# A change to a kernel

A Trainium2 kernel in Tile. Each change is traced through the code before it is run; then its result is given, and at the end why.

## The inputs

The reference program's inputs, by name, type and shape:

~~~text
x: float32 [64, 32, 256]
ctx_1024: float32 [64, 257, 256]
L0_xattn_Wq: float32 [256, 256]
L0_xattn_bq: float32 [256]
L0_xattn_Wk: float32 [256, 256]
L0_xattn_bk: float32 [256]
L0_xattn_Wv: float32 [256, 256]
L0_xattn_bv: float32 [256]
L0_xattn_Wo: float32 [256, 256]
L0_xattn_bo: float32 [256]
L0_attn_Wqkv: float32 [256, 768]
L0_attn_bqkv: float32 [768]
L0_attn_Wout: float32 [256, 256]
L0_attn_bout: float32 [256]
L0_attn_Wgate: float32 [256, 256]
L0_attn_bgate: float32 [256]
L0_attn_pos_bias: float32 [40, 16]
L0_ffn_w_gate: float32 [768, 256]
L0_ffn_w_up: float32 [768, 256]
L0_ffn_w_down: float32 [256, 768]
L1_xattn_Wq: float32 [256, 256]
L1_xattn_bq: float32 [256]
L1_xattn_Wk: float32 [256, 256]
L1_xattn_bk: float32 [256]
L1_xattn_Wv: float32 [256, 256]
L1_xattn_bv: float32 [256]
L1_xattn_Wo: float32 [256, 256]
L1_xattn_bo: float32 [256]
L1_attn_Wqkv: float32 [256, 768]
L1_attn_bqkv: float32 [768]
L1_attn_W1p: float32 [256, 64]
L1_attn_W2p: float32 [256, 64]
L1_attn_plucker_scale: float32 [16]
L1_attn_Wout: float32 [256, 256]
L1_attn_bout: float32 [256]
L1_ffn_w1_w: float32 [1024, 256]
L1_ffn_w1_s: float32 [1024]
L1_ffn_w2_w: float32 [1024, 256]
L1_ffn_w2_s: float32 [1024]
L1_ffn_h1_w: float32 [1024, 1024]
L1_ffn_h1_s: float32 [1024]
L1_ffn_h2_w: float32 [1024, 1024]
L1_ffn_h2_s: float32 [1024]
L1_ffn_w3_w: float32 [256, 1024]
L1_ffn_w3_s: float32 [256]
~~~

## The kernel

This version passes the check below. Parts that the changes do not touch are left out, as marked.

~~~python
from contextlib import ExitStack
import numpy as np
import concourse.bass as bass
import concourse.tile as tile
from concourse import bass_isa, mybir
from concourse._compat import with_exitstack
from concourse.masks import make_identity
F32 = mybir.dt.float32
F32R = mybir.dt.float32r
I32 = mybir.dt.int32
I16 = mybir.dt.int16
AF = mybir.ActivationFunctionType
ALU = mybir.AluOpType
AX = mybir.AxisListType
PSUM = bass.MemoryType.PSUM
B, L, D, S = 64, 32, 256, 257
H, HD = 16, 16
NT = B * L
P = 128
NTILE = NT // P
NST = NTILE // 4
ST = 4 * P
SK = S - 1
F0 = 768
F1 = 1024
NEG = -1.0e30
MAGIC = 12582912.0
QMAX = 32767.0
EPS = 1e-5
_COLS = {}
_n = 0
for _name, _w in (
    ("x0_bq", 2), ("x0_bk", 2), ("a0_bq", 2), ("a0_bk", 2), ("a0_bg", 2),
    ("x1_bq", 2), ("x1_bk", 2), ("a1_bq", 2), ("a1_bk", 2), ("plk", 1),
    ("w1_s", 8), ("w2_s", 8), ("h1_s", 8), ("h2_s", 8),
# ... lines 36 to 38 left out
NCOL = _n
_ROWS = {n: i for i, n in enumerate(
    ("x0_bv", "x0_bo", "a0_bv", "a0_bo", "x1_bv", "x1_bo", "a1_bv", "a1_bo", "w3_s"))}
NROW = len(_ROWS)
F1_W = (("f1_w1", 2, F1), ("f1_w2", 2, F1), ("f1_h1", 8, F1), ("f1_h2", 8, F1), ("f1_w3", 8, D))
M_H8, M_H16, M_CAUSAL, M_BATCH, M_J = 0, 8, 24, 56, 60
NMASK = M_J + 96
def bc(ap, axis, n):
    a = ap.unsqueeze(axis)
    shape = list(a.shape)
    shape[axis] = n
    return a.to_broadcast(shape)
@with_exitstack
def tile_perceiver(ctx: ExitStack, tc: tile.TileContext, d: dict, out: bass.AP):
    nc = tc.nc
    const = ctx.enter_context(tc.tile_pool(name="const", bufs=1))
    small = ctx.enter_context(tc.tile_pool(name="small", bufs=3))
    ps = {}
    def psum_plan(stack, **bufs):
        ps.clear()
        for tag, n in bufs.items():
            ps[tag] = stack.enter_context(
                tc.tile_pool(name=f"ps_{tag}", bufs=n, space=PSUM, reuse_waits="tile")
            )
    def bank(tag):
        tag = tag if tag in ps else "mm"
        return ps[tag].tile([P, 512], F32, tag=tag, name=tag)
    def mm_bank(i):
        return bank("mm") if i % 2 == 0 or "sc" not in ps else bank("sc")
    x = const.tile([P, NTILE, D], F32, tag="x", name="x")
    x_view = d["x"].rearrange("(t p) e -> p t e", p=P)
    for st in range(NST):
        nc.sync.dma_start(x[:, 4 * st : 4 * st + 4, :], x_view[:, 4 * st : 4 * st + 4, :])
    cols = const.tile([P, NCOL], F32, tag="cols", name="cols")
    nc.scalar.dma_start(cols, d["cols"])
    masks = const.tile([P, NMASK], F32, tag="masks", name="masks")
    nc.scalar.dma_start(masks, d["masks"])
    w3_s = const.tile([P, D], F32, tag="w3_s", name="w3_s")
# ... lines 77 to 80 left out
    rowp = upto_f1.enter_context(tc.tile_pool(name="rowp", bufs=1))
    rows = rowp.tile([P, NROW, D], F32, tag="rows", name="rows")
# ... lines 83 to 86 left out
    posb = posp.enter_context(tc.tile_pool(name="posp", bufs=1, side="right")).tile([P, H, L], F32, tag="posb", name="posb")
    nc.scalar.dma_start(posb.rearrange("p h s -> p (h s)"), d["posb"])
    ident = const.tile([P, P], F32, tag="ident", name="ident")
    make_identity(nc, ident)
    eps = const.tile([P, 1], F32, tag="eps", name="eps")
    nc.gpsimd.memset(eps, EPS)
    def col(name, i=0):
        a = _COLS[name][0] + i
        return cols[:, a : a + 1]
    def row(name):
        return rows[:, _ROWS[name], :]
    h8 = masks[:, M_H8 : M_H8 + 8]
# ... lines 99 to 102 left out
    posb2 = rowp.tile([P, 2, 2, 2, 4, L], F32, tag="posb2", name="posb2")
    posr = posb.rearrange("p (m r h) s -> p m r h s", m=2, r=2)
    for i2 in range(2):
        for m in range(2):
            for r in range(2):
                nc.vector.tensor_tensor(posb2[:, r, i2, m], posr[:, m, r], bc(causal, 1, 4), ALU.add)
    posb2 = posb2.rearrange("p r i m h s -> p (r i m h) s")
    posp.close()
    mask0 = bc(causal, 1, 32)
    h4 = const.tile([P, 4], F32, tag="h4", name="h4")
    nc.vector.tensor_tensor(h4, h8[:, 0:4], h8[:, 4:8], ALU.add)
    bias_of_head = {}
    for _b in ("x0_bk", "a0_bk", "a1_bk"):
        bh = const.tile([P, 2, 4], F32, tag=f"bh_{_b}", name=f"bh_{_b}")
        c0 = _COLS[_b][0]
        nc.vector.tensor_tensor(bh, bc(cols[:, c0 : c0 + 2], 2, 4), bc(h4, 1, 2), ALU.mult)
        bias_of_head[_b] = bh
    half_bg = const.tile([P, 2], F32, tag="half_bg", name="half_bg")
    a = _COLS["a0_bg"][0]
    nc.vector.tensor_scalar(half_bg, cols[:, a : a + 2], 0.5, None, ALU.mult)
    def load_w(pool, name, n, kt=2):
        w = pool.tile([P, kt, n], F32, tag=name, name=name)
        nc.sync.dma_start(w, d[name].rearrange("(k p) n -> p k n", p=P))
        return w
    def ln_stats(t0, n, tag):
        st6 = small.tile([P, n, 6], F32, tag=f"st6{tag}", name="st6", bufs=1)
        mv = small.tile([P, n, 2], F32, tag=f"mv{tag}", name="mv", bufs=2)
        for i in range(n):
            nc.vector.bn_stats(st6[:, i, :], x[:, t0 + i, :])
            nc.vector.bn_aggr(mv[:, i, :], st6[:, i, :])
        std = small.tile([P, n], F32, tag=f"std{tag}", name="std", bufs=1)
        nc.scalar.activation(std, mv[:, :, 1], AF.Sqrt, bias=eps)
        rstd = small.tile([P, n], F32, tag=f"rstd{tag}", name="rstd", bufs=2)
        nc.vector.reciprocal(rstd, std)
        return mv, rstd
    def ln_transposed(pool, t0, stats, i0, dst):
        mv, rstd = stats
        xns = []
        for i in range(4):
            xn = pool.tile([P, D], F32, tag="xn", name="xn", bufs=3)
            nc.vector.tensor_scalar(
                xn, x[:, t0 + i, :], mv[:, i0 + i, 0:1], rstd[:, i0 + i : i0 + i + 1],
                ALU.subtract, ALU.mult,
            )
            xns.append(xn)
        for k in range(2):
            pt = bank("tr" if "tr" in ps else "mm")
            for i in range(4):
                nc.tensor.transpose(
                    pt[:, i * P : (i + 1) * P], xns[i][:, k * P : (k + 1) * P], ident
                )
            nc.scalar.copy(dst[:, k, :], pt)
    def proj_T(w, c0, src, i):
        pm = mm_bank(i)
        for k in range(2):
            nc.tensor.matmul(
                pm, lhsT=w[:, k, c0 : c0 + P], rhs=src[:, k, :], start=(k == 0), stop=(k == 1)
            )
        return pm
    def proj_qk(pool, w, c0, src, bias, tag):
        o = pool.tile([P, 2, ST], F32, tag=tag, name=tag, bufs=2)
        for m in range(2):
            pm = proj_T(w, c0 + m * P, src, m)
            nc.scalar.activation(o[:, m, :], pm, AF.Identity, bias=col(bias, m))
        return o
    def proj_k_spread(pool, w, c0, src, bias):
        kb = pool.tile([P, 2, 16, 4, L], F32, tag="kb", name="kb", bufs=2)
        bh = bias_of_head[bias]
        for m in range(2):
            pm = proj_T(w, c0 + m * P, src, 0)
            for h in range(4):
                nc.scalar.activation(
                    kb[:, m, :, h, :],
                    pm.rearrange("p (b l) -> p b l", l=L),
                    AF.Identity,
                    bias=bh[:, m, h : h + 1],
                    scale=h4[:, h : h + 1],
                )
        return kb
    def row2(pool, name):
        r2 = pool.tile([P, 2, D], F32, tag="row2", name="row2", bufs=1)
        nc.gpsimd.tensor_copy(r2, bc(row(name), 1, 2))
        return r2
    def proj_v(w, c0, src, r2, vz):
        for p2 in range(2):
            pm = bank("mm")
            for i2 in range(2):
                i = 2 * p2 + i2
                for k in range(2):
                    nc.tensor.matmul(
                        pm[:, i2 * D : (i2 + 1) * D],
                        lhsT=src[:, k, i * P : (i + 1) * P],
                        rhs=w[:, k, c0 : c0 + D],
                        start=(k == 0), stop=(k == 1),
                    )
            nc.vector.tensor_tensor(
                vz[:, 2 * p2 : 2 * p2 + 2].rearrange("p i q c e -> p (i q) c e")[:, :, 0:3:2, :],
                pm.rearrange("p (q c e) -> p q c e", c=2, e=HD),
                r2.rearrange("p i (q c e) -> p (i q) c e", c=2, e=HD),
                ALU.add,
            )
    def pair_scores(qT, kb, ip, extra=None):
        sc = ps["sc2"].tile([P, 2, 512], F32, tag="sc2", name="sc2")
        for i2 in range(2):
            i = 2 * ip + i2
            c0 = i2 * 256
            if extra is not None:
                lT, jbs = extra
                jb = jbs[i2].rearrange("p b (m r h) s -> p b r m (h s)", m=2, r=2)
                for b in range(4):
                    at = i * P + b * L
                    for r in range(2):
                        nc.tensor.matmul(
                            sc[b * L : (b + 1) * L, r, c0 : c0 + 256],
                            lhsT=lT[:, at : at + L],
                            rhs=jb[:, b, r],
                            start=True, stop=False,
                        )
            for m in range(2):
                for b in range(4):
                    at = i * P + b * L
                    for r in range(2):
                        rs = slice(64 * r, 64 * r + 64)
                        nc.tensor.matmul(
                            sc[b * L : (b + 1) * L, r, c0 + m * P : c0 + (m + 1) * P],
                            lhsT=qT[rs, m, at : at + L],
                            rhs=kb[rs, m, 4 * i + b].rearrange("p h s -> p (h s)"),
                            start=extra is None, stop=extra is None or m == 1,
                        )
        return sc
    def pair_weights(pool, sc, mask):
        sm = pool.tile([P, 32, L], F32, tag="sm", name="sm", bufs=2)
        nc.vector.tensor_tensor(
            sm, sc.rearrange("p r (x s) -> p (r x) s", s=L), mask, ALU.add
        )
        mx = small.tile([P, 32], F32, tag="mx", name="mx")
        nc.vector.tensor_reduce(mx, sm, AX.X, ALU.max)
        nc.vector.tensor_tensor(sm, sm, bc(mx, 2, L), ALU.subtract)
        pe = sm
        nc.scalar.activation(pe, sm, AF.Exp)
        yield
        sums = small.tile([P, 32], F32, tag="sums", name="sums")
        nc.vector.tensor_reduce(sums, pe, AX.X, ALU.add)
        rec = small.tile([P, 32], F32, tag="rec2", name="rec2")
        nc.vector.reciprocal(rec, sums)
        nc.vector.tensor_tensor(pe, pe, bc(rec, 2, L), ALU.mult)
        pt = pool.tile([P, 32, L], F32, tag="pt", name="pt", bufs=1)
        nc.vector.transpose(
            pt.rearrange("p x l -> p (x l)"), pe.rearrange("p x l -> p (x l)")
        )
        pb = pool.tile([P, 32, 4, L], F32, tag="pb", name="pb", bufs=2)
        for b in range(4):
            nc.scalar.activation(pb[:, :, b, :], pt, AF.Copy, scale=bmask[:, b : b + 1])
        return pb
    def pair_out(pool, t, ip, pb, vz, w, gate=None):
        po = bank("o")
        for i2 in range(2):
            for m in range(2):
                for h2 in range(2):
                    for j in range(4):
                        h8 = 2 * j + h2
                        nc.tensor.matmul(
                            po[32 * j : 32 * j + 32, i2 * 256 + m * P : i2 * 256 + (m + 1) * P],
                            lhsT=vz[:, 2 * ip + i2, 4 * m + j, h2 : h2 + 2, :].rearrange(
                                "p c e -> p (c e)"
                            ),
                            rhs=pb[:, (h8 // 4) * 16 + i2 * 8 + m * 4 + h8 % 4].rearrange(
                                "p b l -> p (b l)"
                            ),
                            start=(h2 == 0), stop=(h2 == 1),
                        )
        oT = pool.tile([P, 2, 2, P], F32, tag="oT2", name="oT2", bufs=2)
        if gate is None:
            nc.scalar.copy(oT, po.rearrange("p (i m n) -> p i m n", i=2, m=2))
        else:
            nc.vector.tensor_tensor(
                oT, po.rearrange("p (i m n) -> p i m n", i=2, m=2),
                gate.rearrange("p m (i n) -> p i m n", i=2), ALU.mult,
            )
        yield
        py = bank("o")
        for i2 in range(2):
            for m in range(2):
                nc.tensor.matmul(
                    py[:, i2 * D : (i2 + 1) * D], lhsT=oT[:, i2, m, :], rhs=w[:, m, :],
                    start=(m == 0), stop=(m == 1),
                )
        xs = x[:, t : t + 2, :]
        nc.vector.tensor_tensor(xs, py.rearrange("p (i e) -> p i e", i=2), xs, ALU.add)
    def pair(pool, st, ip, qT, kb, vz, mask, w, gate=None, extra=None):
        sc = pair_scores(qT, kb, ip, extra)
        pb = yield from pair_weights(pool, sc, mask)
        yield from pair_out(pool, 4 * st + 2 * ip, ip, pb, vz, w, gate)
    def pair_pipeline(prelude, pair_, aside=None):
        going = []
        def step():
            for gen in list(going):
                if next(gen, going) is going:
                    going.remove(gen)
        now = prelude(0)
        for st in range(NST):
            for ip in range(2):
                going.append(pair_(st, ip, now))
                step()
                if aside is not None:
                    next(aside, None)
                    next(aside, None)
                if ip == 0 and st + 1 < NST:
                    ahead = prelude(st + 1)
            now = ahead
        while going:
            step()
    def add_row(st, name):
        xs = x[:, 4 * st : 4 * st + 4, :]
        nc.gpsimd.tensor_tensor(xs, xs, bc(row(name), 1, 4), ALU.add)
    def value_tiles(pool):
        vzs = []
        for n in range(2):
            vz = pool.tile([P, 4, 8, 3, HD], F32, tag=f"vz{n}", name=f"vz{n}", bufs=1)
            nc.gpsimd.memset(vz, 0.0)
            vzs.append(vz)
        return vzs
    NF = F0 // P
    upto_x1 = ExitStack()
    w_f0 = upto_x1.enter_context(tc.tile_pool(name="w_f0", bufs=1, side="right"))
    wupT = w_f0.tile([P, 2, F0], F32, tag="wupT", name="wupT")
    wgtT = w_f0.tile([P, 2, F0], F32, tag="wgtT", name="wgtT")
    wdnT = w_f0.tile([P, NF, D], F32, tag="wdnT", name="wdnT")
    def dequantize(pool):
        for name, dst, no, ni in (
            ("f0_gt", wgtT, F0, D), ("f0_up", wupT, F0, D), ("f0_dn", wdnT, D, F0),
        ):
            a = no // P
            w = pool.tile([P, a, ni], F32, tag="w", name="w", bufs=1)
            nc.sync.dma_start(w, d[name].rearrange("(a p) i -> p a i", p=P))
            nb = a * ni // 32
            wb = w.rearrange("p a (n e) -> p (a n) e", e=32)
            yield
            s = pool.tile([P, nb], F32, tag="s", name="s", bufs=1)
            nc.vector.tensor_reduce(s, wb, AX.X, ALU.max, apply_absolute_value=True)
            nc.vector.tensor_scalar(s, s, 1.0 / 7.0, 1e-12, ALU.mult, ALU.max)
            rs = pool.tile([P, nb], F32, tag="rs", name="rs", bufs=1)
            nc.vector.reciprocal(rs, s)
            yield
            nc.vector.tensor_tensor(wb, wb, bc(rs, 2, 32), ALU.mult)
            nc.vector.tensor_scalar(w, w, MAGIC, MAGIC, ALU.add, ALU.subtract)
            yield
            nc.vector.tensor_tensor(wb, wb, bc(s, 2, 32), ALU.mult)
            flat = dst.rearrange("p k n -> p (k n)")
            blocks = [(k, j) for k in range(ni // P) for j in range(a)]
            for n0 in range(0, len(blocks), 4):
                yield
                pt = bank("mm")
                for n, (k, j) in enumerate(blocks[n0 : n0 + 4]):
                    nc.tensor.transpose(
                        pt[:, n * P : (n + 1) * P], w[:, j, k * P : (k + 1) * P], ident
                    )
                nc.scalar.copy(flat[:, n0 * P : (n0 + 4) * P], pt)
    with (
        ExitStack() as psx,
        tc.tile_pool(name="w_l0", bufs=1) as wp,
        tc.tile_pool(name="l0", bufs=1) as pool,
    ):
        psum_plan(psx, mm=2, o=2, sc2=2)
        dequantizing = dequantize(pool)
        x0_wk = load_w(wp, "x0_wk", D)
        c_view = d["ctx32T"].rearrange("(k p) n -> p k n", p=P)
        def load_c(st):
            if st < NST:
                cTs[st] = wp.tile([P, 2, ST], F32, tag="cT", name="cT", bufs=2)
                nc.sync.dma_start(cTs[st], c_view[:, :, st * ST : (st + 1) * ST])
        cTs = {}
        load_c(0)
        x0_wq = load_w(wp, "x0_wq", D)
        x0_wv = load_w(wp, "x0_wv", D)
        x0_wo = load_w(wp, "x0_wo", D)
        load_c(1)
        a0_wqkv = load_w(wp, "a0_wqkv", 3 * D)
        a0_wg = load_w(wp, "a0_wg", D)
        a0_wo = load_w(wp, "a0_wo", D)
        vzs = value_tiles(pool)
        stats = ln_stats(0, NTILE, "all")
        r2 = row2(pool, "x0_bv")
        def prelude_x0(st, r2=r2):
            xT = pool.tile([P, 2, ST], F32, tag="xT", name="xT", bufs=2)
            ln_transposed(pool, 4 * st, stats, 4 * st, xT)
            add_row(st, "x0_bo")
            cs = cTs[st]
            kb = proj_k_spread(pool, x0_wk, 0, cs, "x0_bk")
            qT = proj_qk(pool, x0_wq, 0, xT, "x0_bq", "qT")
            proj_v(x0_wv, 0, cs, r2, vzs[st % 2])
            load_c(st + 2)
            return kb, qT
        def pair_x0(st, ip, pre):
            kb, qT = pre
            return pair(pool, st, ip, qT, kb, vzs[st % 2], mask0, x0_wo)
        pair_pipeline(prelude_x0, pair_x0, dequantizing)
        r2 = row2(pool, "a0_bv")
        def prelude_a0(st, r2=r2):
            xT = pool.tile([P, 2, ST], F32, tag="xT", name="xT", bufs=2)
            ln_transposed(pool, 4 * st, ln_stats(4 * st, 4, "st"), 0, xT)
            add_row(st, "a0_bo")
            kb = proj_k_spread(pool, a0_wqkv, D, xT, "a0_bk")
            qT = proj_qk(pool, a0_wqkv, 0, xT, "a0_bq", "qT")
            gate = pool.tile([P, 2, ST], F32, tag="gate", name="gate", bufs=2)
            for m in range(2):
                pm = proj_T(a0_wg, m * P, xT, m)
                nc.scalar.activation(
                    gate[:, m, :], pm, AF.Tanh, bias=half_bg[:, m : m + 1], scale=0.5
                )
            nc.vector.tensor_scalar(gate, gate, 0.5, 0.5, ALU.mult, ALU.add)
            proj_v(a0_wqkv, 2 * D, xT, r2, vzs[st % 2])
            return kb, qT, gate
        def pair_a0(st, ip, pre):
            kb, qT, gate = pre
            return pair(
                pool, st, ip, qT, kb, vzs[st % 2], posb2, a0_wo,
                gate[:, :, ip * 2 * P : (ip + 1) * 2 * P],
            )
        pair_pipeline(prelude_a0, pair_a0, dequantizing)
        for _ in dequantizing:
            pass
    w_l1 = upto_f1.enter_context(tc.tile_pool(name="w_l1", bufs=1, reuse_waits="tile"))
    x1_wq = load_w(w_l1, "x1_wq", D)
    x1_wk = load_w(w_l1, "x1_wk", D)
    x1_wv = load_w(w_l1, "x1_wv", D)
    x1_wo = load_w(w_l1, "x1_wo", D)
    a1_wqkv = load_w(w_l1, "a1_wqkv", 3 * D)
    a1_wp = load_w(w_l1, "a1_wp", P)
    a1_wo = load_w(w_l1, "a1_wo", D)
    ps4 = ExitStack()
    psum_plan(ps4, pp=3, o=2)
    magic = const.tile([P, 1], F32, tag="magic", name="magic")
    nc.gpsimd.memset(magic, MAGIC)
    def wide():
        return ps["pp"].tile([P, 2, ST], F32, tag="pp", name="pp")
    def low(t):
        return t.bitcast(I16).rearrange("p (n two) -> p n two", two=2)[:, :, 0]
    def absmax(dst, src):
        nc.vector.tensor_reduce(dst, src, AX.X, ALU.max, apply_absolute_value=True)
    with tc.tile_pool(name="f0", bufs=1, reuse_waits="tile") as pool:
        def scale_of(mx, tag, pre=None):
            m1 = small.tile([P, 1], F32, tag="m1", name="m1")
            nc.vector.tensor_reduce(m1, mx, AX.X, ALU.max)
            m2 = small.tile([P, 1], F32, tag="m2", name="m2")
            nc.gpsimd.partition_all_reduce(m2, m1, P, bass_isa.ReduceOp.max)
            s = small.tile([P, 1], F32, tag=f"s{tag}", name="s", bufs=1)
            if pre is not None:
                nc.vector.tensor_tensor(m2, m2, pre, ALU.mult)
            nc.vector.tensor_scalar(s, m2, 1.0 / QMAX, 1e-12, ALU.mult, ALU.max)
            r = small.tile([P, 1], F32, tag=f"r{tag}", name="r", bufs=1)
            nc.vector.reciprocal(r, s)
            if pre is not None:
                nc.vector.tensor_tensor(r, r, pre, ALU.mult)
            return s, r
        xT = pool.tile([P, NST, 2, ST], F32, tag="xT", name="xT")
        mx = small.tile([P, NST], F32, tag="mx_x", name="mx_x", bufs=1)
        for st in range(NST):
            mv, rstd = ln_stats(4 * st, 4, "st")
            xns = []
            for i in range(4):
                xn = pool.tile([P, D], F32, tag="xn", name="xn", bufs=8)
                nc.vector.tensor_scalar(
                    xn, x[:, 4 * st + i, :], mv[:, i, 0:1], rstd[:, i : i + 1],
                    ALU.subtract, ALU.mult,
                )
                xns.append(xn)
            pt = wide()
            for k in range(2):
                for i in range(4):
                    nc.tensor.transpose(
                        pt[:, k, i * P : (i + 1) * P], xns[i][:, k * P : (k + 1) * P], ident
                    )
            nc.scalar.copy(xT[:, st], pt)
            absmax(mx[:, st : st + 1], pt.rearrange("p k n -> p (k n)"))
        sx, rx = scale_of(mx, "x")
        for st in range(NST):
            xs = xT[:, st].rearrange("p k n -> p (k n)")
            nc.vector.tensor_scalar(xs, xs, rx, MAGIC, ALU.mult, ALU.add)
            nc.vector.tensor_scalar(xs, xs, MAGIC, sx, ALU.subtract, ALU.mult)
        NC = 2 * NF
        u = pool.tile([P, NF, NT], F32, tag="u", name="u")
        g = pool.tile([P, NF, NT], F32, tag="g", name="g")
        def chunk(t, c):
            return t[:, c // 2, (c % 2) * 1024 : (c % 2 + 1) * 1024]
        def project(w, t, c, mx):
            m, n2 = c // 2, c % 2
            pm = wide()
            for i in range(2):
                for k in range(2):
                    nc.tensor.matmul(
                        pm[:, i, :], lhsT=w[:, k, m * P : (m + 1) * P],
                        rhs=xT[:, 2 * n2 + i, k, :], start=(k == 0), stop=(k == 1),
                    )
            pm = pm.rearrange("p i n -> p (i n)")
            nc.scalar.copy(chunk(t, c), pm)
            absmax(mx[:, c : c + 1], pm)
        mx = small.tile([P, NC], F32, tag="mx_g", name="mx", bufs=1)
        for c in range(NC):
            project(wgtT, g, c, mx)
        sg, rg = scale_of(mx, "g")
        mxu = small.tile([P, NC], F32, tag="mx_u", name="mx", bufs=1)
        mxh = small.tile([P, NC], F32, tag="mx_h", name="mx", bufs=1)
        for c in range(NC):
            project(wupT, u, c, mxu)
            gm = chunk(g, c)
            nc.scalar.activation(gm, gm, AF.Identity, bias=magic, scale=rg)
            sig = pool.tile([P, 1024], F32, tag="sig", name="sig", bufs=3)
            nc.scalar.activation(sig, low(gm), AF.Sigmoid, scale=sg)
            nc.vector.tensor_scalar(sig, sig, 192.0, 192.0 + 65535.0 / 65536.0, ALU.add, ALU.min)
            nc.vector.scalar_tensor_tensor(gm, sig, 192.0, low(gm), ALU.subtract, ALU.mult)
            absmax(mxh[:, c : c + 1], gm)
        su, ru = scale_of(mxu, "u")
        sh, rh = scale_of(mxh, "h", sg)
        mx = small.tile([P, NC], F32, tag="mx_o", name="mx", bufs=1)
        for c in range(NC):
            gm, um = chunk(g, c), chunk(u, c)
            nc.scalar.activation(um, um, AF.Identity, bias=magic, scale=ru)
            nc.scalar.activation(gm, gm, AF.Identity, bias=magic, scale=rh)
            nc.vector.tensor_tensor(um, low(gm), low(um), ALU.mult)
            absmax(mx[:, c : c + 1], um)
        shu = small.tile([P, 1], F32, tag="shu", name="shu", bufs=1)
        nc.vector.tensor_tensor(shu, sh, su, ALU.mult)
        so, ro = scale_of(mx, "o", shu)
        for n in range(NST):
            for m3 in range(2):
                um = u[:, 3 * m3 : 3 * m3 + 3, n * ST : (n + 1) * ST]
                if n == 0:
                    nc.vector.tensor_scalar(um, um, ro, MAGIC, ALU.mult, ALU.add)
                else:
                    nc.scalar.activation(um, um, AF.Identity, bias=magic, scale=ro)
                nc.vector.tensor_scalar(um, um, MAGIC, None, ALU.subtract)
            for t in range(4 * n, 4 * n + 4, 2):
                po = bank("o")
                for i in range(2):
                    for m in range(NF):
                        nc.tensor.matmul(
                            po[:, i * D : (i + 1) * D],
                            lhsT=u[:, m, (t + i) * P : (t + i + 1) * P], rhs=wdnT[:, m, :],
# ... lines 542 to 548 left out
    psum_plan(ps4, s4=1, mm=3, o=1)
    w_f1a = ctx.enter_context(tc.tile_pool(name="w_f1a", bufs=1, side="right", reuse_waits="tile"))
    f1_first = {}
    ctx_v = d["ctxT"].rearrange("(k p) b s -> p k b s", p=P)
    with tc.tile_pool(name="x1", bufs=1, reuse_waits="tile") as pool:
        bv2 = pool.tile([P, 2, D], F32, tag="bv2", name="bv2")
        nc.gpsimd.tensor_copy(bv2, bc(row("x1_bv"), 1, 2))
        h2m = pool.tile([P, 2], F32, tag="h2m", name="h2m")
        nc.vector.tensor_reduce(h2m, h8.rearrange("p (r h) -> p h r", h=2), AX.X, ALU.add)
        h2one = pool.tile([P, 2], F32, tag="h2one", name="h2one")
        nc.vector.tensor_scalar(h2one, h2m, 4.0, None, ALU.mult)
        cts = {}
        def load_ctx(b2):
            if b2 < B // 2:
                cts[b2] = pool.tile([P, 2, 2, S], F32, tag="ct", name="ct", bufs=4)
                for k in range(2):
                    nc.sync.dma_start(cts[b2][:, k], ctx_v[:, k, 2 * b2 : 2 * b2 + 2, :])
        for b2 in range(3):
            load_ctx(b2)
        lost = small.tile([P, 22], F32, tag="lost", name="lost", bufs=1)
        def check_weights():
            c = 0
            for name, kt, n in F1_W:
                v = d[name].rearrange("(k p) n -> p k n", p=P)
                step = F1 // n
                for k in range(0, kt, step):
                    w = pool.tile([P, step, n], F32, tag="wck", name="wck", bufs=2)
                    nc.sync.dma_start(w, v[:, k : k + step, :])
                    if kt == 2:
                        if name not in f1_first:
                            f1_first[name] = w_f1a.tile([P, kt, n], F32R, tag=name, name=name)
                        r = f1_first[name][:, k : k + step, :]
                    else:
                        r = pool.tile([P, step, n], F32R, tag="wckr", name="wckr", bufs=2)
# ... lines 583 to 591 left out
        def spread2(qT, i):
            qb = pool.tile([P, 2, 4, 2, L], F32, tag="qb", name="qb", bufs=2)
            for m in range(2):
                nc.vector.tensor_tensor(
                    qb[:, m],
                    bc(qT[:, m, i * P : (i + 1) * P].rearrange("p (b l) -> p b l", b=4), 2, 2),
                    bc(bc(h2m, 1, 4), 3, L),
                    ALU.mult,
                )
            return qb
        def last_values(t):
            cx = pool.tile([P, 2, 4, L], F32, tag="cx", name="cx", bufs=2)
# ... lines 604 to 612 left out
            vx = pool.tile([P, D], F32, tag="vx", name="vx", bufs=2)
            nc.vector.tensor_tensor(vx, pm[:, :D], row("x1_bv"), ALU.add)
            return vx
        def attend(b, qb):
            j = b % 4
            ct = cts[b // 2][:, :, b % 2, :]
            kb = pool.tile([P, 2, S], F32, tag="kb", name="kb", bufs=2)
# ... lines 620 to 627 left out
            vb = pool.tile([P, 2, D], F32, tag="vb", name="vb", bufs=3)
# ... lines 629 to 636 left out
            sc = ps["s4"].tile([P, 4, 512], F32, tag="s4", name="s4")
# ... lines 638 to 646 left out
            nm = small.tile([P, 4], F32, tag="nm", name="nm", bufs=3)
            nc.vector.tensor_reduce(nm, sc[:, :, :S], AX.X, ALU.max, negate=True)
            pe = pool.tile([P, 4, S], F32, tag="pe", name="pe", bufs=2)
            sums = small.tile([P, 4], F32, tag="sums4", name="sums", bufs=3)
# ... lines 651 to 655 left out
            rec = small.tile([P, 4], F32, tag="rec4", name="rec", bufs=3)
# ... lines 657 to 660 left out
        def weigh(b, pe, vb, po, px):
            j = b % 4
            pT = pool.tile([P, 2, 4, P], F32, tag="pT", name="pT", bufs=2)
# ... lines 664 to 687 left out
        def close(t, po, px, vx):
            tmp = pool.tile([P, H, HD], F32, tag="tmpx", name="tmpx", bufs=2)
# ... lines 690 to 693 left out
            o1 = pool.tile([P, 2, 4, L], F32, tag="o1", name="o1", bufs=2)
# ... lines 695 to 708 left out
            oT = pool.tile([P, 2, P], F32, tag="oT", name="oT", bufs=2)
# ... lines 710 to 720 left out
        def queries(st):
            xT = pool.tile([P, 2, ST], F32, tag="xT", name="xT", bufs=2)
            ln_transposed(pool, 4 * st, ln_stats(4 * st, 4, "st"), 0, xT)
            add_row(st, "x1_bo")
            return proj_qk(pool, x1_wq, 0, xT, "x1_bq", "qT")
        pending, closing = None, iter(())
        qT = queries(0)
        for t in range(NTILE):
            qb = spread2(qT, t % 4)
            po = None
            px = pool.tile([P, H], F32, tag="px", name="px", bufs=2)
# ... lines 732 to 756 left out
    with ExitStack() as psx, tc.tile_pool(name="a1", bufs=1, reuse_waits="tile") as pool:
        psum_plan(psx, mm=2, o=2, sc2=2)
        vzs = value_tiles(pool)
        NP = 4 * H
        def lines_of(st, xT):
            p1 = pool.tile([P, 4, 64], F32, tag="p1", name="p1")
            p2 = pool.tile([P, 4, 64], F32, tag="p2", name="p2")
# ... lines 764 to 775 left out
            ln = pool.tile([P, NP, 6], F32, tag="ln", name="ln")
            tmp = pool.tile([P, NP, 6], F32, tag="lt", name="lt")
# ... lines 778 to 788 left out
            ss = pool.tile([P, NP], F32, tag="ss", name="ss", bufs=2)
# ... lines 790 to 792 left out
            rn = pool.tile([P, NP], F32, tag="rn", name="rn", bufs=2)
# ... lines 794 to 799 left out
            lT = pool.tile([96, ST], F32, tag="lT", name="lT", bufs=2)
# ... lines 801 to 803 left out
            jT = pool.tile([96, ST], F32, tag="jT", name="jT", bufs=2)
            nc.scalar.activation(jT, pj[:96, :], AF.Copy, scale=col("plk")[:96])
            return lT, jT
        r2 = row2(pool, "a1_bv")
        def prelude_a1(st, r2=r2):
            xT = pool.tile([P, 2, ST], F32, tag="xT", name="xT")
            ln_transposed(pool, 4 * st, ln_stats(4 * st, 4, "st"), 0, xT)
            add_row(st, "a1_bo")
            lT, jT = lines_of(st, xT)
            kb = proj_k_spread(pool, a1_wqkv, D, xT, "a1_bk")
            qT = proj_qk(pool, a1_wqkv, 0, xT, "a1_bq", "qT")
            proj_v(a1_wqkv, 2 * D, xT, r2, vzs[st % 2])
            return kb, qT, lT, jT
        def pair_a1(st, ip, pre):
            kb, qT, lT, jT = pre
            jbs = []
            for i in (2 * ip, 2 * ip + 1):
                jb = pool.tile([96, 4, H, L], F32, tag="jb", name="jb", bufs=2)
# ... lines 822 to 830 left out
    MF = F1 // P
    out_v = out.rearrange("(t p) e -> p t e", p=P)
    lost1 = small.tile([P, 1], F32, tag="lost1", name="lost1", bufs=1)
    nc.vector.tensor_reduce(lost1, lost, AX.X, ALU.max)
    lost2 = small.tile([P, 1], F32, tag="lost2", name="lost2", bufs=1)
    nc.gpsimd.partition_all_reduce(lost2, lost1, P, bass_isa.ReduceOp.max)
    flag = small.tile([P, 1], I32, tag="flag", name="flag", bufs=1)
# ... lines 838 to 840 left out
    def add_out(pool, t, po):
        y = pool.tile([P, D], F32, tag="y", name="y", bufs=2)
        nc.vector.tensor_tensor(y, po[:, :D], w3_s, ALU.mult)
        nc.vector.tensor_tensor(y, y, x[:, t, :], ALU.add)
        nc.sync.dma_start(out_v[:, t, :], y)
    def feed_forward_exact(ctx):
        psum_plan(ctx, tr=2, mm=4, o=2)
        wp = ctx.enter_context(tc.tile_pool(name="w_f1", bufs=1))
        pool = ctx.enter_context(tc.tile_pool(name="f1", bufs=1))
        w = dict(f1_first)
        for name, kt, n in F1_W[2:]:
            w[name] = wp.tile([P, kt, n], F32R, tag=name, name=name)
            v = d[name].rearrange("(k p) n -> p k n", p=P)
            step = F1 // n
            for k in range(0, kt, step):
                c = pool.tile([P, step, n], F32, tag="raw", name="raw", bufs=4)
                nc.sync.dma_start(c, v[:, k : k + step, :])
                nc.any.tensor_copy(w[name][:, k : k + step, :], c)
        def mm2(pm, w, k0, c0, hl, n, kt):
            for k in range(kt):
                for part in range(2):
                    nc.tensor.matmul(
                        pm, lhsT=w[:, k, c0 : c0 + P], rhs=hl[k][:, part, :],
                        start=(k == 0 and part == 0), stop=(k == kt - 1 and part == 1),
                    )
        def split(src, dst):
            nc.vector.tensor_copy(dst[:, 0, :], src)
            nc.vector.tensor_tensor(dst[:, 1, :], src, dst[:, 0, :].bitcast(F32), ALU.subtract)
        def parts():
            return pool.tile([P, 2, ST], F32R, tag="hl", name="hl", bufs=15)
        for st in range(NST):
            mv, rstd = ln_stats(4 * st, 4, "st")
            xns = []
            for i in range(4):
                xn = pool.tile([P, D], F32, tag="xn", name="xn", bufs=4)
# ... lines 876 to 881 left out
            for k in range(2):
# ... lines 883 to 887 left out
                hl = pool.tile([P, 2, ST], F32R, tag="xT", name="xT", bufs=2)
# ... lines 889 to 892 left out
            for m in range(MF):
# ... lines 894 to 897 left out
                sl = pool.tile([P, ST], F32, tag="sl", name="sl", bufs=2)
# ... lines 899 to 905 left out
            for name, sc in (("f1_h1", "h1_s"), ("f1_h2", "h2_s")):
                hn = []
                for m in range(MF):
                    pm = bank("mm")
                    mm2(pm, w[name], 0, m * P, h, ST, MF)
                    g = pool.tile([P, ST], F32, tag="sl", name="g", bufs=2)
# ... lines 912 to 926 left out
    def feed_forward(ctx):
        psum_plan(ctx, tr=2, mm=2, sc=2, o=2)
        wp = ctx.enter_context(tc.tile_pool(name="w_f1", bufs=1))
        pool = ctx.enter_context(tc.tile_pool(name="f1", bufs=1))
        w = {name: load_w(wp, name, n, kt=kt) for name, kt, n in F1_W}
        for st in range(NST):
            xT = pool.tile([P, 2, ST], F32, tag="xT", name="xT", bufs=1)
            ln_transposed(pool, 4 * st, ln_stats(4 * st, 4, "st"), 0, xT)
            h = pool.tile([P, MF, ST], F32, tag="h", name="h", bufs=2)
            for m in range(MF):
                pa = proj_T(w["f1_w1"], m * P, xT, 0)
                sl = pool.tile([P, ST], F32, tag="sl", name="sl", bufs=2)
# ... lines 939 to 943 left out
            for name, sc in (("f1_h1", "h1_s"), ("f1_h2", "h2_s")):
                hn = pool.tile([P, MF, ST], F32, tag="h", name="h", bufs=2)
# ... lines 946 to 968 left out
def _masks():
    m = np.zeros((P, NMASK), np.float32)
    p = np.arange(P)
    m[p, M_H8 + p // HD] = 0.25
    m[p[:96], M_H16 + p[:96] // 6] = 1.0
    m[:, M_CAUSAL : M_CAUSAL + L] = np.where(np.arange(L)[None] <= (p % L)[:, None], 0.0, NEG)
    m[p, M_BATCH + p // L] = 1.0
    for c, sign in enumerate((1.0, -1.0, 1.0, 1.0, -1.0, 1.0)):
        for h in range(H):
            m[6 * h + c, M_J + 6 * h + 5 - c] = sign
    return m
def _layout(a):
    T = np.ascontiguousarray
# ... lines 982 to 1018 left out
def kernel(**inputs):
# ... lines 1020 to 1023 left out
    for name, a in _layout({k: np.asarray(v) for k, v in inputs.items()}).items():
        a = np.ascontiguousarray(a)
        arrays[f"in_{name}_dram"] = a
        aps[name] = nc.dram_tensor(
            f"in_{name}_dram", a.shape, mybir.dt.from_np(a.dtype), kind="ExternalInput"
        ).ap()
    out = nc.dram_tensor("out_0_dram", (NT, D), F32, kind="ExternalOutput").ap()
# ... lines 1031 to 1035 left out
~~~

## The check

Each version is built for the chip and then run in the instruction-level simulator with its race detector on. The run must end, and the outputs must be finite and agree with the reference within bounds. A version can fail by a data race, a semaphore race, a deadlock, NaN or inf, wrong values, a read of memory that it has not written, or a refusal by the build. The simulator fills memory that was never written with NaN and refuses most reads of bytes that still belong to an earlier tile. Tile gives a tile its slot at its first write; tiles of one tag take their slots in the order in which the code first writes them, while other ready work may be reordered; a deadlock over slots is found when the kernel is built. The race detector takes semaphore waits and drains, with what follows from them, as order. Queue order serves between TensorE's matmuls and transposes, except in the row-tile case below; on another engine it does not order a compute instruction's write after an earlier compute instruction's read, whatever the distance. It also counts as data races, when nothing orders them, two engines on one PSUM bank and 32-partition quadrant, reads included; two matmuls from different row tiles of one tiling mode into one bank and quadrant; and two Pool instructions in which different Q7 cores both read or both write the same 16 partitions, the cores being counted from each operand's start partition. A wait on an engine's compute instruction covers its earlier compute instructions. Most reads of SBUF or PSUM bytes last written under another tensor's name are refused, padding included.

## Change 1, to the kernel above

~~~diff
--- before.py
+++ after.py
@@ -67,8 +67,9 @@
         return bank("mm") if i % 2 == 0 or "sc" not in ps else bank("sc")
     x = const.tile([P, NTILE, D], F32, tag="x", name="x")
     x_view = d["x"].rearrange("(t p) e -> p t e", p=P)
-    for st in range(NST):
-        nc.sync.dma_start(x[:, 4 * st : 4 * st + 4, :], x_view[:, 4 * st : 4 * st + 4, :])
+    def load_x(n):
+        nc.sync.dma_start(x[:, 2 * n : 2 * n + 2, :], x_view[:, 2 * n : 2 * n + 2, :])
+    load_x(0)
     cols = const.tile([P, NCOL], F32, tag="cols", name="cols")
     nc.scalar.dma_start(cols, d["cols"])
     masks = const.tile([P, NMASK], F32, tag="masks", name="masks")
@@ -183,8 +184,8 @@
         r2 = pool.tile([P, 2, D], F32, tag="row2", name="row2", bufs=1)
         nc.gpsimd.tensor_copy(r2, bc(row(name), 1, 2))
         return r2
-    def proj_v(w, c0, src, r2, vz):
-        for p2 in range(2):
+    def proj_v(w, c0, src, r2, vz, np2=2):
+        for p2 in range(np2):
             pm = bank("mm")
             for i2 in range(2):
                 i = 2 * p2 + i2
@@ -328,6 +329,8 @@
     wupT = w_f0.tile([P, 2, F0], F32, tag="wupT", name="wupT")
     wgtT = w_f0.tile([P, 2, F0], F32, tag="wgtT", name="wgtT")
     wdnT = w_f0.tile([P, NF, D], F32, tag="wdnT", name="wdnT")
+    f0_xT = w_f0.tile([P, NST, 2, ST], F32, tag="f0_xT", name="f0_xT")
+    f0_mx = w_f0.tile([P, NTILE // 2], F32, tag="f0_mx", name="f0_mx")
     def dequantize(pool):
         for name, dst, no, ni in (
             ("f0_gt", wgtT, F0, D), ("f0_up", wupT, F0, D), ("f0_dn", wdnT, D, F0),
@@ -358,68 +361,160 @@
                         pt[:, n * P : (n + 1) * P], w[:, j, k * P : (k + 1) * P], ident
                     )
                 nc.scalar.copy(flat[:, n0 * P : (n0 + 4) * P], pt)
+    def absmax(dst, src):
+        nc.vector.tensor_reduce(dst, src, AX.X, ALU.max, apply_absolute_value=True)
     with (
         ExitStack() as psx,
         tc.tile_pool(name="w_l0", bufs=1) as wp,
         tc.tile_pool(name="l0", bufs=1) as pool,
     ):
-        psum_plan(psx, mm=2, o=2, sc2=2)
-        dequantizing = dequantize(pool)
+        psum_plan(psx, mm=3, o=1, sc2=2)
+        NP2 = NTILE // 2
+        c_view = d["ctx32T"].rearrange("(k p) n -> p k n", p=P)
+        cTs = {}
+        def load_c(n):
+            if n < NP2:
+                cTs[n] = wp.tile([P, 2, 2 * P], F32, tag="cT", name="cT", bufs=3)
+                nc.sync.dma_start(cTs[n], c_view[:, :, n * 2 * P : (n + 1) * 2 * P])
+        x0_wq = load_w(wp, "x0_wq", D)
+        load_c(0)
         x0_wk = load_w(wp, "x0_wk", D)
-        c_view = d["ctx32T"].rearrange("(k p) n -> p k n", p=P)
-        def load_c(st):
-            if st < NST:
-                cTs[st] = wp.tile([P, 2, ST], F32, tag="cT", name="cT", bufs=2)
-                nc.sync.dma_start(cTs[st], c_view[:, :, st * ST : (st + 1) * ST])
-        cTs = {}
-        load_c(0)
-        x0_wq = load_w(wp, "x0_wq", D)
         x0_wv = load_w(wp, "x0_wv", D)
+        load_x(1)
+        load_c(1)
         x0_wo = load_w(wp, "x0_wo", D)
-        load_c(1)
+        load_x(2)
+        load_c(2)
+        load_x(3)
         a0_wqkv = load_w(wp, "a0_wqkv", 3 * D)
         a0_wg = load_w(wp, "a0_wg", D)
         a0_wo = load_w(wp, "a0_wo", D)
-        vzs = value_tiles(pool)
-        stats = ln_stats(0, NTILE, "all")
-        r2 = row2(pool, "x0_bv")
-        def prelude_x0(st, r2=r2):
-            xT = pool.tile([P, 2, ST], F32, tag="xT", name="xT", bufs=2)
-            ln_transposed(pool, 4 * st, stats, 4 * st, xT)
-            add_row(st, "x0_bo")
-            cs = cTs[st]
-            kb = proj_k_spread(pool, x0_wk, 0, cs, "x0_bk")
-            qT = proj_qk(pool, x0_wq, 0, xT, "x0_bq", "qT")
-            proj_v(x0_wv, 0, cs, r2, vzs[st % 2])
-            load_c(st + 2)
-            return kb, qT
-        def pair_x0(st, ip, pre):
-            kb, qT = pre
-            return pair(pool, st, ip, qT, kb, vzs[st % 2], mask0, x0_wo)
-        pair_pipeline(prelude_x0, pair_x0, dequantizing)
-        r2 = row2(pool, "a0_bv")
-        def prelude_a0(st, r2=r2):
-            xT = pool.tile([P, 2, ST], F32, tag="xT", name="xT", bufs=2)
-            ln_transposed(pool, 4 * st, ln_stats(4 * st, 4, "st"), 0, xT)
-            add_row(st, "a0_bo")
-            kb = proj_k_spread(pool, a0_wqkv, D, xT, "a0_bk")
-            qT = proj_qk(pool, a0_wqkv, 0, xT, "a0_bq", "qT")
-            gate = pool.tile([P, 2, ST], F32, tag="gate", name="gate", bufs=2)
-            for m in range(2):
-                pm = proj_T(a0_wg, m * P, xT, m)
+        for n in range(4, NP2):
+            load_x(n)
+        dequantizing = dequantize(pool)
+        vzs = []
+        for n in range(4):
+            vz = pool.tile([P, 2, 8, 3, HD], F32, tag=f"vz{n}", name=f"vz{n}", bufs=1)
+            nc.gpsimd.memset(vz, 0.0)
+            vzs.append(vz)
+        r2_x0 = row2(pool, "x0_bv")
+        r2_a0 = row2(pool, "a0_bv")
+        def norm_T(n, dst, mx=None):
+            mv, rstd = ln_stats(2 * n, 2, "pr")
+            xns = []
+            for i in range(2):
+                xn = pool.tile([P, D], F32, tag="xn", name="xn", bufs=3)
+                nc.vector.tensor_scalar(
+                    xn, x[:, 2 * n + i, :], mv[:, i, 0:1], rstd[:, i : i + 1],
+                    ALU.subtract, ALU.mult,
+                )
+                xns.append(xn)
+            pt = bank("mm")
+            for k in range(2):
+                for i in range(2):
+                    nc.tensor.transpose(
+                        pt[:, k * 2 * P + i * P : k * 2 * P + (i + 1) * P],
+                        xns[i][:, k * P : (k + 1) * P], ident,
+                    )
+            nc.scalar.copy(dst, pt.rearrange("p (k n) -> p k n", k=2))
+            if mx is not None:
+                absmax(mx, pt)
+        def proj2(w, c0, src):
+            pm = bank("mm")
+            for m in range(2):
+                for k in range(2):
+                    nc.tensor.matmul(
+                        pm[:, m * 2 * P : (m + 1) * 2 * P],
+                        lhsT=w[:, k, c0 + m * P : c0 + (m + 1) * P], rhs=src[:, k, :],
+                        start=(k == 0), stop=(k == 1),
+                    )
+            return pm.rearrange("p (m n) -> p m n", m=2)
+        def queries2(w, c0, src, bias):
+            pm = proj2(w, c0, src)
+            q = pool.tile([P, 2, 2 * P], F32, tag="qT", name="qT", bufs=2)
+            for m in range(2):
+                nc.scalar.activation(q[:, m, :], pm[:, m], AF.Identity, bias=col(bias, m))
+            return q
+        def keys2(w, c0, src, bias):
+            pm = proj2(w, c0, src)
+            kb = pool.tile([P, 2, 8, 4, L], F32, tag="kb", name="kb", bufs=2)
+            bh = bias_of_head[bias]
+            for m in range(2):
+                for h in range(4):
+                    nc.scalar.activation(
+                        kb[:, m, :, h, :], pm[:, m].rearrange("p (b l) -> p b l", l=L),
+                        AF.Identity, bias=bh[:, m, h : h + 1], scale=h4[:, h : h + 1],
+                    )
+            return kb
+        def add_row2(n, name):
+            xs = x[:, 2 * n : 2 * n + 2, :]
+            nc.gpsimd.tensor_tensor(xs, xs, bc(row(name), 1, 2), ALU.add)
+        slot = [0]
+        def next_vz():
+            slot[0] += 1
+            return vzs[slot[0] % 4]
+        def pair_x0(n):
+            xT = pool.tile([P, 2, 2 * P], F32, tag="xT", name="xT", bufs=2)
+            norm_T(n, xT)
+            add_row2(n, "x0_bo")
+            vz = next_vz()
+            cs = cTs[n]
+            proj_v(x0_wv, 0, cs, r2_x0, vz, 1)
+            qT = queries2(x0_wq, 0, xT, "x0_bq")
+            kb = keys2(x0_wk, 0, cs, "x0_bk")
+            load_c(n + 3)
+            yield
+            yield from attend2(n, qT, kb, vz, mask0, x0_wo)
+        def pair_a0(n):
+            xT = pool.tile([P, 2, 2 * P], F32, tag="xT", name="xT", bufs=2)
+            norm_T(n, xT)
+            add_row2(n, "a0_bo")
+            vz = next_vz()
+            proj_v(a0_wqkv, 2 * D, xT, r2_a0, vz, 1)
+            qT = queries2(a0_wqkv, 0, xT, "a0_bq")
+            gate = pool.tile([P, 2, 2 * P], F32, tag="gate", name="gate", bufs=4)
+            pm = proj2(a0_wg, 0, xT)
+            for m in range(2):
                 nc.scalar.activation(
-                    gate[:, m, :], pm, AF.Tanh, bias=half_bg[:, m : m + 1], scale=0.5
+                    gate[:, m, :], pm[:, m], AF.Tanh, bias=half_bg[:, m : m + 1], scale=0.5
                 )
             nc.vector.tensor_scalar(gate, gate, 0.5, 0.5, ALU.mult, ALU.add)
-            proj_v(a0_wqkv, 2 * D, xT, r2, vzs[st % 2])
-            return kb, qT, gate
-        def pair_a0(st, ip, pre):
-            kb, qT, gate = pre
-            return pair(
-                pool, st, ip, qT, kb, vzs[st % 2], posb2, a0_wo,
-                gate[:, :, ip * 2 * P : (ip + 1) * 2 * P],
-            )
-        pair_pipeline(prelude_a0, pair_a0, dequantizing)
+            kb = keys2(a0_wqkv, D, xT, "a0_bk")
+            yield
+            yield from attend2(n, qT, kb, vz, posb2, a0_wo, gate)
+        def attend2(n, qT, kb, vz, mask, w, gate=None):
+            sc = pair_scores(qT, kb, 0)
+            weights = pair_weights(pool, sc, mask)
+            next(weights)
+            yield
+            pb = None
+            try:
+                next(weights)
+            except StopIteration as done:
+                pb = done.value
+            yield
+            yield from pair_out(pool, 2 * n, 0, pb, vz, w, gate)
+        order = [("x", 0), ("x", 1), ("x", 2), ("x", 3)]
+        for n in range(4):
+            order += [("a", n), ("x", n + 4)]
+        order += [("a", n) for n in range(4, 8)]
+        gens = [pair_x0(n) if k == "x" else pair_a0(n) for k, n in order]
+        def go(i):
+            if 0 <= i < len(gens):
+                next(gens[i], None)
+        go(0)
+        for s in range(len(gens) + 3):
+            go(s - 1)
+            go(s)
+            go(s - 2)
+            go(s + 1)
+            go(s - 2)
+            if 3 <= s and order[s - 3][0] == "a":
+                n = order[s - 3][1]
+                norm_T(n, f0_xT[:, n // 2, :, (n % 2) * 2 * P : (n % 2 + 1) * 2 * P], f0_mx[:, n : n + 1])
+            if s > 0:
+                next(dequantizing, None)
+                next(dequantizing, None)
         for _ in dequantizing:
             pass
     w_l1 = upto_f1.enter_context(tc.tile_pool(name="w_l1", bufs=1, reuse_waits="tile"))
@@ -438,8 +533,6 @@
         return ps["pp"].tile([P, 2, ST], F32, tag="pp", name="pp")
     def low(t):
         return t.bitcast(I16).rearrange("p (n two) -> p n two", two=2)[:, :, 0]
-    def absmax(dst, src):
-        nc.vector.tensor_reduce(dst, src, AX.X, ALU.max, apply_absolute_value=True)
     with tc.tile_pool(name="f0", bufs=1, reuse_waits="tile") as pool:
         def scale_of(mx, tag, pre=None):
             m1 = small.tile([P, 1], F32, tag="m1", name="m1")
@@ -455,27 +548,8 @@
             if pre is not None:
                 nc.vector.tensor_tensor(r, r, pre, ALU.mult)
             return s, r
-        xT = pool.tile([P, NST, 2, ST], F32, tag="xT", name="xT")
-        mx = small.tile([P, NST], F32, tag="mx_x", name="mx_x", bufs=1)
-        for st in range(NST):
-            mv, rstd = ln_stats(4 * st, 4, "st")
-            xns = []
-            for i in range(4):
-                xn = pool.tile([P, D], F32, tag="xn", name="xn", bufs=8)
-                nc.vector.tensor_scalar(
-                    xn, x[:, 4 * st + i, :], mv[:, i, 0:1], rstd[:, i : i + 1],
-                    ALU.subtract, ALU.mult,
-                )
-                xns.append(xn)
-            pt = wide()
-            for k in range(2):
-                for i in range(4):
-                    nc.tensor.transpose(
-                        pt[:, k, i * P : (i + 1) * P], xns[i][:, k * P : (k + 1) * P], ident
-                    )
-            nc.scalar.copy(xT[:, st], pt)
-            absmax(mx[:, st : st + 1], pt.rearrange("p k n -> p (k n)"))
-        sx, rx = scale_of(mx, "x")
+        xT = f0_xT
+        sx, rx = scale_of(f0_mx, "x")
         for st in range(NST):
             xs = xT[:, st].rearrange("p k n -> p (k n)")
             nc.vector.tensor_scalar(xs, xs, rx, MAGIC, ALU.mult, ALU.add)
~~~

### Trace

1. The diff, hunk by hunk.
 - x load: one loop of 4-tile DMAs becomes `load_x(n)` over 2 tiles; only `load_x(0)` is issued there.
 - `proj_v` gains `np2=2`. The context line above it, `row2`, is unaltered.
 - `w_f0` gains `f0_xT` [P,4,2,512] and `f0_mx` [P,8].
 - `absmax` moves up.
 - Layer 0 is rewritten: PSUM plan mm=3, o=1, sc2=2; tag `cT` bufs=3 at half width; four `vz` tiles of [P,2,8,3,16]; `r2_x0` and `r2_a0`, both made at the start; `norm_T`, `proj2`, `queries2`, `keys2`, `add_row2`; 16 generators driven by `go`, with f0's normalisation moved into that loop.
 - The f0 pool loses its own `xT`, `xn` and `mx_x` and reads `f0_xT` and `f0_mx`.

2. x load. Calls are 0, then 1, 2, 3, then 4 to 7; each covers tiles 2n and 2n+1, so all 16 tiles are written once. `norm_T(7)` reads tiles 14 and 15, loaded by `load_x(7)`, which is written before any generator runs. Closed.

3. `proj_v` with np2=1: `i` runs 0 and 1, `src[:, k, i*P:(i+1)*P]` stays inside 256 columns, and `vz[:, 0:2]` fits the new shape. `pair_out` with ip=0 reads `vz[:, 0]` and `vz[:, 1]`. The middle `c` block stays 0 from the memset. Closed.

4. Space. PSUM takes 3 + 1 + 2·2 = 8 banks, exactly 8. In SBUF, `f0_xT` adds 16384 bytes. In layer 0, `kb` falls from 2·16384 to 2·8192, `xT` and `qT` each fall from 8192 to 4096, and `cT` from 8192 to 6144; `vz` stays at 12288 and `gate` at 8192. The net is smaller. In f0 the pool drops the same 16384 for `xT`. Where `upto_x1` is closed lies in omitted lines. No refusal shows here.

5. Generator timing. Each generator has five parts: prelude, scores with exp, `pb`, `po` with `oT`, then `py` and the update of x. `go(0)` runs generator 0's prelude. At trip s the calls run: part 3 of s-1, part 2 of s, part 4 of s-2, part 1 of s+1, part 5 of s-2.
 - s=0: part 2 of g0, part 1 of g1.
 - s=2: part 3 of g1, part 2 of g2, part 4 of g0, part 1 of g3, part 5 of g0.
 - s=17: part 5 of g15. s=18: only the f0 normalisation of `order[15]`, which is a7.
 `order` is x0, x1, x2, x3, a0, x4, a1, x5, a2, x6, a3, x7, a4, a5, a6, a7. a0 is g4, with its prelude at s=3, after x0 ended at s=2. a7 is g15, prelude at s=14; x7 is g11, ended at s=13. Data order is right, and every column of `f0_mx` and every piece of `f0_xT` is written.

6. Does part 3 lose its result? `next(weights)` the second time raises StopIteration carrying `pb`, which is caught. `pb` of g(i+1) is first written at s=i+2, just before g(i) reads its own in part 4; bufs=2 covers two live tiles. `gate` has 4 slots and lives from s=i-1 to s=i+2. Both close.

7. Tag `o` with bufs=1. `po` of g(s-2) is written and read in part 4, then `py` in part 5, with only a prelude (tag `mm`) between. A single slot serves, since `oT` frees `po` before `py` is needed. Closed by that code order.

8. Tag `cT`: `load_c(0..2)` fill three slots; x_n's prelude issues `load_c(n+3)` after its own reads of `cTs[n]`. For n=0, slot 0 is released by x0's `proj2` and `proj_v`. Closed.

9. Tag `row2`. The builder is
 `r2 = pool.tile([P, 2, D], F32, tag="row2", name="row2", bufs=1)`
 followed by the copy that is its first write. The diff calls it twice in succession: `r2_x0 = row2(pool, "x0_bv")`, `r2_a0 = row2(pool, "a0_bv")`. Is one slot enough? The first copy takes the slot. The copy for `r2_a0` must wait for the release of `r2_x0`, which follows every access to it, the last being `proj_v` in x7's prelude (g11, s=10). In the old code the second `row2` came after all of layer x0, so its reads were over; here the lifetimes overlap.

10. Can x7's `proj_v` run without `r2_a0`? a0's `proj_v` (g4, s=3) has its add reading `r2_a0`, so it waits on that copy. a0's `vz` is therefore unwritten, its `po` matmuls cannot run, and x tiles 0 and 1 do not get a0's update.
 - Path through `mm`: at s=7 the f0 `norm_T(0)` reads x tiles 0 and 1 after a0's update, and its transposes are the first write of an `mm` tile. That tile comes before x7's `proj_v` `pm` (s=10) in the tag's code order, and first writes of one tag keep that order. So x7's `pm` waits for a0.
 - Path through `o`: x5 (g7) uses `vzs[0]`, as does x7 (g11: slot count 12, 12 % 4 = 0). x7's write of it must follow x5's `po` reads, and x5's `po` follows a0's `po` on the single `o` slot.
 Either closes a cycle: `r2_a0` copy → release of `r2_x0` → x7's add → a0's `po` or update → a0's add → `r2_a0` copy.

11. Could reordering of ready work break it? Neither path depends on queue position: both rest on slot release, true data dependence and first-write order within a tag. No schedule has the copy ready.

12. Remaining places. `absmax(mx, pt)` reads the same PSUM bank as the ScalarE copy; Tile serialises two engines on a bank. `add_row2` on GpSimd touches SBUF only. `scale_of(f0_mx)` reads 8 written columns. Nothing earlier shows.

13. Weighing. The overlap of two `row2` tiles on one slot is certain on every schedule and is met while slots are assigned, before any simulated run. The forecast is a deadlock over slots found at build.

Verdict before the run: it deadlocks (chance of passing: 3 in 100).

### Result

The version deadlocked.

~~~text
DeadlockException: Deadlock detected!
Tile row2_166 (needed by I-167, InstTensorCopy from kernel.py::185) is waiting for a slot of tag 'row2' (without tag= or offset=, a tile's tag is its name) of pool 'l0' (bufs=1); all of that tag's slots are held by row2_164.
Tile w_1374 (needed by I-1375, InstDMACopy from kernel.py::340) is waiting for a slot of tag 'w' (without tag= or offset=, a tile's tag is its name) of pool 'l0' (bufs=1); all of that tag's slots are held by w_881.
Tile pb_1203 (needed by I-1204, InstActivation from kernel.py::256) is waiting for a slot of tag 'pb' (without tag= or offset=, a tile's tag is its name) of pool 'l0' (bufs=2); all of that tag's slots are held by pb_1049, pb_895.
Tile mm_1310 (needed by I-1311, InstMatmult from kernel.py::426) is waiting for a slot of tag 'mm' (without tag= or offset=, a tile's tag is its name) of pool 'ps_mm' (bufs=3); all of that tag's slots are held by mm_1304, mm_676, mm_996.
Tile pt_1386 (needed by I-1387, InstStreamTranspose from kernel.py::251) is waiting for a slot of tag 'pt' (without tag= or offset=, a tile's tag is its name) of pool 'l0' (bufs=1); all of that tag's slots are held by pt_1201.
If the tiles on a line above must be live at the same time, raise bufs= for their tag or give some of them another tag.
  line 1105, in kernel: with tile.TileContext(nc) as tc:
~~~

## Trying a fix

Steps 9 and 10 found this: `row2_166`, first written by I-167 at line 185, is `r2_a0`, and `row2_164`, holding the single slot in `l0`, is `r2_x0`. Both must be live together, so each needs its own slot; naming the tag after the row supplies one.

~~~diff
--- before.py
+++ after.py
@@ -182,5 +182,5 @@
         return kb
     def row2(pool, name):
-        r2 = pool.tile([P, 2, D], F32, tag="row2", name="row2", bufs=1)
+        r2 = pool.tile([P, 2, D], F32, tag=f"row2_{name}", name="row2", bufs=1)
         nc.gpsimd.tensor_copy(r2, bc(row(name), 1, 2))
         return r2
~~~

The two copies take different slots, so neither waits for the other's release, and `a1` still has one such tile. The extra slot costs 2048 bytes per partition in `l0`, where halved `kb`, `xT` and `qT` and the smaller `cT` free 26624 against 16384 for `f0_xT`. The other lines of the message look like followers of this stall. A slot cycle or a race hidden behind the deadlock is the remaining risk, though the rotations of `pb`, `gate`, `vz` and `o` count out. Chance of passing: 88 in 100.

The patched version passed the check.

The run confirms that two tags remove the wait and that no slot cycle, race or space refusal was hidden behind it; the patched version was not run on a chip. It cures the fault and gives up no overlap and no part of the change, only 2048 bytes per partition in `l0`. The waits on `w`, `pb`, `mm` and `pt` are gone with it. One detail of the try is off: `cT` is allocated in `w_l0`, so of the 26624 bytes freed 24576 lie in `l0` and 2048 in `w_l0`. The printed code shows no other place to mend.

## Why change 1 failed

The deciding rule is Tile's: a slot returns only after all accesses to its holder, and with bufs=1 a second tile of the tag waits for that at its first write. In the kernel before the change the second `row2` stood after `pair_pipeline(prelude_x0, pair_x0, dequantizing)`, when all reads of the first were already written. Interleaving the x and a pairs, with both rows made at the start, took that protection away.

On a chip. The build stops while the instructions are being ordered, so no program exists and nothing reaches a chip.

The trace in hindsight. Steps 9 and 10 decided it, and the overlap of the two rows and both cycles hold. One detail of step 10 does not: "a0's `vz` is therefore unwritten". g4 takes slot count 5, so `vzs[1]`, which the memset filled and x0 (count 1) wrote; only a0's own values are missing. The build likely stalled before its `mm` cycle came up: the matmul at line 426 is `proj2`'s, and the three held banks fit the unfinished `proj_v` adds of a0, a1 and a2, while f0's `norm_T(0)` is written after a2's prelude at s=7. The step counts in 5 and the byte sums in 4 recount correctly. The patched version passes, which also settles the space, `o` and `cT` questions of steps 4, 7 and 8. Step 1 counts `mx_x` to the f0 pool, but the removed line makes it with `small.tile`.

To carry over. When a change interleaves two phases that used to run one after the other, check each helper that allocates under a fixed tag in both phases, and count the tiles that must be live at once against its `bufs`. A new tile that finds no free slot only waits, unless every tile that holds one still has an access that depends, directly or through other slots or a fixed order, on the new tile; then it deadlocks, and another slot for the tag, tags of their own for the tiles, or a code order in which they are not live together can cure it.
